# Rescheduling of the chunk pipeline: second half of the uv projection moved into the next turn, router logits and expert order shifted, attention value sum moved fully onto TensorE

A Trainium2 kernel in raw Bass, reviewed for correctness before it was run.

## The reference

~~~python
import numpy as np
import jax
import jax.numpy as jnp
def _softmax(x, axis=-1):
    return jax.nn.softmax(x, axis=axis)
def _gelu(x):
    return jax.nn.gelu(x, approximate=True)
def _silu(x):
    return jax.nn.silu(x)
def _sigmoid(x):
    return jax.nn.sigmoid(x)
def _layernorm(x, axis=-1, eps=1e-05):
    m = jnp.mean(x, axis=axis, keepdims=True)
    v = jnp.var(x, axis=axis, keepdims=True)
    return (x - m) / jnp.sqrt(v + eps)
def _scatter_add(tgt, idx, src, axis=0):
    return tgt.at[idx].add(src)
def _segment_sum(src, seg, n):
    return jax.ops.segment_sum(src, seg, n)
kernel_name = 'mk_early_fusion_embed_d1_tok_img256_r4_d23538'
def setup_inputs(seed: int=0):
    np.random.seed(seed)
    _w = jnp.asarray
    def _rec_inputs():
        import jax
        import jax.numpy as jnp
        _rk = jax.random.key(seed)
        x = -7.10856e-05 + 0.999911 * jax.random.normal(jax.random.fold_in(_rk, 1), (64, 1, 128, 128), jnp.float32)
        x_txt = jax.random.randint(jax.random.fold_in(_rk, 51), (64, 32), 0, 2048, jnp.int32)
        return (x, x_txt)
    x, x_txt = _rec_inputs()
    def _L0_tok_setup():
        import jax, jax.numpy as jnp
        import numpy as np
        INV_SQRT2 = 0.7071067811865476
        def haar_dwt2(x):
            lo = (x[..., ::2] + x[..., 1::2]) * INV_SQRT2
            hi = (x[..., ::2] - x[..., 1::2]) * INV_SQRT2
            cA = (lo[..., ::2, :] + lo[..., 1::2, :]) * INV_SQRT2
            cH = (lo[..., ::2, :] - lo[..., 1::2, :]) * INV_SQRT2
            cV = (hi[..., ::2, :] + hi[..., 1::2, :]) * INV_SQRT2
            cD = (hi[..., ::2, :] - hi[..., 1::2, :]) * INV_SQRT2
            return (cA, (cH, cV, cD))
        def wavedec2_maps(x, levels):
            a = x
            details = []
            for _ in range(levels):
                a, d = haar_dwt2(a)
                details.append(d)
            maps = [a]
            for d in reversed(details):
                maps.extend(d)
            return maps
        key = jax.random.key(seed)
        k1, k2 = jax.random.split(key)
        B, H, W_img = (64, 256, 256)
        x = jax.random.normal(k1, (B, 1, H, W_img), dtype=jnp.float32)
        n_maps = 1 + 3 * 2
        W = jax.random.normal(k2, (n_maps, 64), dtype=jnp.float32) * (1.0 / np.sqrt(n_maps))
        b = jnp.zeros((64,), dtype=jnp.float32)
        return {'x': x, 'W': W, 'b': b}
    _L0_tok_all = _L0_tok_setup()
    _L0_tok_in = {k: v for k, v in _L0_tok_all.items() if k in ('W', 'b')}
    del _L0_tok_all
    def _L0_txt_setup():
        import jax, jax.numpy as jnp
        import numpy as np
        D = 64
        NLEAF = 8
        N_INTERNAL = 7
        N_STRUCT = 2048
        COMP_V = 256
        OP_V = 64
        EPS = 1e-05
        def _layer_norm(x, gamma, beta):
            mu = jnp.mean(x, axis=-1, keepdims=True)
            var = jnp.mean(jnp.square(x - mu), axis=-1, keepdims=True)
            return (x - mu) * jax.lax.rsqrt(var + EPS) * gamma + beta
        key = jax.random.key(seed)
        ks = jax.random.split(key, 8)
        struct_indices = jax.random.randint(ks[0], (32, 512), 0, N_STRUCT)
        leaf_ids = jax.random.randint(ks[1], (N_STRUCT, NLEAF), 0, COMP_V).astype(jnp.int32)
        op_ids = jax.random.randint(ks[2], (N_STRUCT, N_INTERNAL), 0, OP_V).astype(jnp.int32)
        comp_emb = jax.random.normal(ks[3], (COMP_V, D), dtype=jnp.float32)
        op_emb = jax.random.normal(ks[4], (OP_V, D), dtype=jnp.float32)
        W_bin = jax.random.normal(ks[5], (3 * D, D), dtype=jnp.float32) / np.sqrt(3 * D)
        b_bin = jnp.zeros((D,), dtype=jnp.float32)
        gamma = jnp.ones((D,), dtype=jnp.float32)
        beta = jnp.zeros((D,), dtype=jnp.float32)
        return {'struct_indices': struct_indices, 'leaf_ids': leaf_ids, 'op_ids': op_ids, 'comp_emb': comp_emb, 'op_emb': op_emb, 'W_bin': W_bin, 'b_bin': b_bin, 'gamma': gamma, 'beta': beta}
    _L0_txt_all = _L0_txt_setup()
    _L0_txt_in = {k: v for k, v in _L0_txt_all.items() if k in ('leaf_ids', 'op_ids', 'comp_emb', 'op_emb', 'W_bin', 'b_bin', 'gamma', 'beta')}
    del _L0_txt_all
    def _L0_attn_setup():
        import jax, jax.numpy as jnp
        import numpy as np
        KERNEL_SIZE = 3
        DILATIONS = (1, 2, 3)
        def _window(t, dilation, ksize):
            B, N, C = t.shape
            pad = dilation * (ksize - 1) // 2
            tp = jnp.pad(t, ((0, 0), (pad, pad), (0, 0)))
            idx = jnp.arange(N)[:, None] + jnp.arange(ksize)[None, :] * dilation
            return tp[:, idx, :]
        key = jax.random.key(seed)
        k0, k1, k2 = jax.random.split(key, 3)
        B, N, C = (16, 1024, 64)
        x = jax.random.normal(k0, (B, N, C), jnp.float32)
        Wqkv = jax.random.normal(k1, (len(DILATIONS), C, 3 * C), jnp.float32) * 0.02
        Wproj = jax.random.normal(k2, (C, C), jnp.float32) * 0.02
        bproj = jnp.zeros((C,), jnp.float32)
        return {'x': x, 'Wqkv': Wqkv, 'Wproj': Wproj, 'bproj': bproj}
    _L0_attn_all = _L0_attn_setup()
    _L0_attn_in = {k: v for k, v in _L0_attn_all.items() if k in ('Wqkv', 'Wproj', 'bproj')}
    del _L0_attn_all
    def _L0_ffn_setup():
        import jax, jax.numpy as jnp
        import numpy as np
        E = 8
        K = 2
        D = 64
        H = 128
        DOUT = 64
        EPS = 1e-05
        key = jax.random.key(seed)
        ks = jax.random.split(key, 9)
        s = 0.02
        return {'x': jax.random.normal(ks[0], (4, 2048, D), jnp.float32), 'gamma': 1.0 + 0.05 * jax.random.normal(ks[1], (D,), jnp.float32), 'beta': 0.05 * jax.random.normal(ks[2], (D,), jnp.float32), 'Wr': 0.01 * jax.random.normal(ks[3], (D, E), jnp.float32), 'br': jnp.zeros((E,), jnp.float32), 'W1': s * jax.random.normal(ks[4], (E, D, H), jnp.float32), 'b1': s * jax.random.normal(ks[5], (E, H), jnp.float32), 'W2': s * jax.random.normal(ks[6], (E, H, DOUT), jnp.float32), 'b2': s * jax.random.normal(ks[7], (E, DOUT), jnp.float32)}
    _L0_ffn_all = _L0_ffn_setup()
    _L0_ffn_in = {k: v for k, v in _L0_ffn_all.items() if k in ('gamma', 'beta', 'Wr', 'br', 'W1', 'b1', 'W2', 'b2')}
    del _L0_ffn_all
    return {'x': x, 'x_txt': x_txt, 'L0_tok_W': _L0_tok_in['W'], 'L0_tok_b': _L0_tok_in['b'], 'L0_txt_leaf_ids': _L0_txt_in['leaf_ids'], 'L0_txt_op_ids': _L0_txt_in['op_ids'], 'L0_txt_comp_emb': _L0_txt_in['comp_emb'], 'L0_txt_op_emb': _L0_txt_in['op_emb'], 'L0_txt_W_bin': _L0_txt_in['W_bin'], 'L0_txt_b_bin': _L0_txt_in['b_bin'], 'L0_txt_gamma': _L0_txt_in['gamma'], 'L0_txt_beta': _L0_txt_in['beta'], 'L0_attn_Wqkv': _L0_attn_in['Wqkv'], 'L0_attn_Wproj': _L0_attn_in['Wproj'], 'L0_attn_bproj': _L0_attn_in['bproj'], 'L0_ffn_gamma': _L0_ffn_in['gamma'], 'L0_ffn_beta': _L0_ffn_in['beta'], 'L0_ffn_Wr': _L0_ffn_in['Wr'], 'L0_ffn_br': _L0_ffn_in['br'], 'L0_ffn_W1': _L0_ffn_in['W1'], 'L0_ffn_b1': _L0_ffn_in['b1'], 'L0_ffn_W2': _L0_ffn_in['W2'], 'L0_ffn_b2': _L0_ffn_in['b2']}
def reference(x, x_txt, L0_tok_W, L0_tok_b, L0_txt_leaf_ids, L0_txt_op_ids, L0_txt_comp_emb, L0_txt_op_emb, L0_txt_W_bin, L0_txt_b_bin, L0_txt_gamma, L0_txt_beta, L0_attn_Wqkv, L0_attn_Wproj, L0_attn_bproj, L0_ffn_gamma, L0_ffn_beta, L0_ffn_Wr, L0_ffn_br, L0_ffn_W1, L0_ffn_b1, L0_ffn_W2, L0_ffn_b2):
    import jax
    import jax.numpy as jnp
    def _L0_tok_ref(x, W, b):
        import jax, jax.numpy as jnp
        import numpy as np
        INV_SQRT2 = 0.7071067811865476
        def haar_dwt2(x):
            lo = (x[..., ::2] + x[..., 1::2]) * INV_SQRT2
            hi = (x[..., ::2] - x[..., 1::2]) * INV_SQRT2
            cA = (lo[..., ::2, :] + lo[..., 1::2, :]) * INV_SQRT2
            cH = (lo[..., ::2, :] - lo[..., 1::2, :]) * INV_SQRT2
            cV = (hi[..., ::2, :] + hi[..., 1::2, :]) * INV_SQRT2
            cD = (hi[..., ::2, :] - hi[..., 1::2, :]) * INV_SQRT2
            return (cA, (cH, cV, cD))
        def wavedec2_maps(x, levels):
            a = x
            details = []
            for _ in range(levels):
                a, d = haar_dwt2(a)
                details.append(d)
            maps = [a]
            for d in reversed(details):
                maps.extend(d)
            return maps
        imgs = x[:, 0]
        B = imgs.shape[0]
        maps = wavedec2_maps(imgs, 2)
        proc = [jax.image.resize(m, (B, 8, 8), method='bilinear') for m in maps]
        feat = jnp.stack(proc, axis=1)
        feat = feat.reshape(B, feat.shape[1], 64).transpose(0, 2, 1)
        return feat @ W + b
    def _L0_txt_ref(struct_indices, leaf_ids, op_ids, comp_emb, op_emb, W_bin, b_bin, gamma, beta):
        import jax, jax.numpy as jnp
        import numpy as np
        D = 64
        NLEAF = 8
        N_INTERNAL = 7
        N_STRUCT = 2048
        COMP_V = 256
        OP_V = 64
        EPS = 1e-05
        def _layer_norm(x, gamma, beta):
            mu = jnp.mean(x, axis=-1, keepdims=True)
            var = jnp.mean(jnp.square(x - mu), axis=-1, keepdims=True)
            return (x - mu) * jax.lax.rsqrt(var + EPS) * gamma + beta
        h = _layer_norm(comp_emb[leaf_ids], gamma, beta)
        off = 0
        while h.shape[1] > 1:
            n = h.shape[1] // 2
            ops = op_emb[op_ids[:, off:off + n]]
            cat = jnp.concatenate([ops, h[:, 0::2], h[:, 1::2]], axis=-1)
            h = _layer_norm(jnp.einsum('nkc,cd->nkd', cat, W_bin) + b_bin, gamma, beta)
            off += n
        root = h[:, 0]
        out = root[struct_indices]
        mask = (struct_indices > 1)[..., None]
        return jnp.where(mask, out, jnp.zeros((), dtype=out.dtype))
    def _L0_attn_ref(x, Wqkv, Wproj, bproj):
        import jax, jax.numpy as jnp
        import numpy as np
        KERNEL_SIZE = 3
        DILATIONS = (1, 2, 3)
        def _window(t, dilation, ksize):
            B, N, C = t.shape
            pad = dilation * (ksize - 1) // 2
            tp = jnp.pad(t, ((0, 0), (pad, pad), (0, 0)))
            idx = jnp.arange(N)[:, None] + jnp.arange(ksize)[None, :] * dilation
            return tp[:, idx, :]
        B, N, C = x.shape
        scale = C ** (-0.5)
        outs = []
        for i, d in enumerate(DILATIONS):
            qkv = x @ Wqkv[i]
            q, k, v = jnp.split(qkv, 3, axis=-1)
            kw = _window(k, d, KERNEL_SIZE)
            vw = _window(v, d, KERNEL_SIZE)
            logits = jnp.einsum('bnc,bnkc->bnk', q, kw) * scale
            attn = jax.nn.softmax(logits, axis=-1)
            outs.append(jnp.einsum('bnk,bnkc->bnc', attn, vw))
        combined = jnp.mean(jnp.stack(outs, axis=0), axis=0)
        return combined @ Wproj + bproj
    def _L0_ffn_ref(x, gamma, beta, Wr, br, W1, b1, W2, b2):
        import jax, jax.numpy as jnp
        import numpy as np
        E = 8
        K = 2
        D = 64
        H = 128
        DOUT = 64
        EPS = 1e-05
        mu = jnp.mean(x, axis=-1, keepdims=True)
        var = jnp.mean(jnp.square(x - mu), axis=-1, keepdims=True)
        xn = (x - mu) * jax.lax.rsqrt(var + EPS) * gamma + beta
        logits = jnp.einsum('bsd,de->bse', xn, Wr) + br
        top_vals, top_idx = jax.lax.top_k(logits, K)
        w = jax.nn.softmax(top_vals, axis=-1)
        w_full = jnp.einsum('bsk,bske->bse', w, jax.nn.one_hot(top_idx, E, dtype=w.dtype))
        y = jnp.zeros(x.shape[:-1] + (DOUT,), x.dtype)
        for e in range(E):
            h = jax.nn.gelu(jnp.einsum('bsd,dh->bsh', xn, W1[e]) + b1[e], approximate=False)
            y_e = jnp.einsum('bsh,hd->bsd', h, W2[e]) + b2[e]
            y = y + y_e * w_full[..., e, None]
        return y
    h = _L0_tok_ref(x, L0_tok_W, L0_tok_b)
    h = jnp.concatenate([h, _L0_txt_ref(x_txt, L0_txt_leaf_ids, L0_txt_op_ids, L0_txt_comp_emb, L0_txt_op_emb, L0_txt_W_bin, L0_txt_b_bin, L0_txt_gamma, L0_txt_beta)], axis=1)
    h = h + _L0_attn_ref(_layernorm(h, axis=-1), L0_attn_Wqkv, L0_attn_Wproj, L0_attn_bproj)
    h = h + _L0_ffn_ref(_layernorm(h, axis=-1), L0_ffn_gamma, L0_ffn_beta, L0_ffn_Wr, L0_ffn_br, L0_ffn_W1, L0_ffn_b1, L0_ffn_W2, L0_ffn_b2)
    return h
_drawn_inputs = setup_inputs
def setup_inputs(seed=0):
    import zlib
    import numpy as np
    out = dict(_drawn_inputs(seed))
    spreads = {'L0_tok_b': (0.0, 0.1),
     'L0_txt_b_bin': (0.0, 0.1),
     'L0_txt_gamma': (1.0, 0.2),
     'L0_txt_beta': (0.0, 0.1),
     'L0_attn_bproj': (0.0, 0.1),
     'L0_ffn_br': (0.0, 0.272)}
    factors = {'L0_attn_Wqkv': 3.105,
     'L0_attn_Wproj': 3.261,
     'L0_ffn_gamma': 8.0,
     'L0_ffn_beta': 8.0,
     'L0_ffn_Wr': 4.761,
     'L0_ffn_W1': 2.715,
     'L0_ffn_b1': 8.0,
     'L0_ffn_W2': 2.787,
     'L0_ffn_b2': 4.601}
    for name, (base, spread) in spreads.items():
        noise = np.random.default_rng([zlib.crc32(name.encode()), seed]).standard_normal(out[name].shape)
        drawn = base * np.exp(spread * noise) if base else spread * noise
        out[name] = jnp.asarray(drawn.astype(out[name].dtype))
    for name, factor in factors.items():
        out[name] = (out[name] * factor).astype(out[name].dtype)
    return out
~~~

## The kernel before

This version passed the check below.

Parts that the change does not touch are left out, as marked.

~~~python
from contextlib import ExitStack
import numpy as np
import concourse.bass as bass
from concourse import mybir
F32 = mybir.dt.float32
F32R = mybir.dt.float32r
BF16 = mybir.dt.bfloat16
I32 = mybir.dt.int32
U32 = mybir.dt.uint32
ALU = mybir.AluOpType
ACT = mybir.ActivationFunctionType
AX = mybir.AxisListType
P = 128
B = 64
D = 64
NTOK = 96
T = NTOK // 2
TXT_T = 16
CH = 4
NCH = T // CH
HALO = 3
DIL = (1, 2, 3)
ND = 3
KW = 3
EPS = 1e-5
EPS2 = EPS * EPS
IMG = 128
NG = 4
G8 = 8 * NG
NLEAF = 8
NOP = 7
NID = 16
SP = 16
TXT = 2048
VB = 512
NE = 8
HID = 128
NHT = 4
NEG = -1e30
# ... lines 40 to 56 left out
def build(nc, x):
    ctx = ExitStack()
    with ctx:
        def sb(name, shape, dt=F32):
            return ctx.enter_context(nc.sbuf_tensor(name, shape, dt))
        def sem(name):
            return ctx.enter_context(nc.semaphore(name))
        PS = ctx.enter_context(nc.psum_tensor("PS", [P, 8, 512], F32))
# ... lines 65 to 71 left out
        REG = (T + 2 * HALO) * 2 * ND * D
# ... lines 73 to 265 left out
        def apart(eng, s, value, addressed=False):
# ... lines 267 to 270 left out
            eng.wait_ge(s, value)
        def has(k, first, last):
            return not isinstance(k, int) or first <= k <= last
        def upto(k, n):
# ... lines 275 to 280 left out
        def logit_products(eng, k, i):
            u = ap_of(uv[:, bass.ds(k * CH + HALO, 1), D * i:D * i + 1], [[2 * ND * D, CH], [0, KW], [1, D]])
            return eng.tensor_tensor(products(i), u, window(D, zall, k * CH, i, 0), ALU.mult)
        def value_products(eng, k, i):
            a = ap_of(at[:, 0:1, KW * i:KW * i + 1], [[ND * KW, CH], [1, KW], [0, D]])
            return eng.tensor_tensor(products(i), a, window(2 * ND * D, uv, k * CH, i, D * (ND + i)), ALU.mult)
        LOOP = (3, NCH - 3)
        def turns(eng, turn, count=None):
            for k in range(LOOP[0]):
                before = count.value() if count else 0
                turn(k)
            if count:
# ... lines 293 to 299 left out
            if count:
                count.leave(LOOP[1] - LOOP[0])
            for k in range(LOOP[1], NCH + 2):
                turn(k)
        LOG = 2 * ND * D
        def chunk_of(n):
            if isinstance(n, int):
                return NCH - 1 if n == 0 else n - 1
            return n - 1
        @block.sync
        def _(sp):
            sp.dma_start(tok[:, :], x["tok"]).then_inc(ld_tok, 16)
            sp.dma_start(ident[:, :], x["ident"]).then_inc(ld_const, 16)
            sp.dma_start(gt[:, :], x["gt"]).then_inc(ld_const, 16)
            sp.dma_start(iota3[:, :], x["iota3"]).then_inc(ld_const, 16)
# ... lines 315 to 332 left out
            def store(k):
                sp.wait_ge(out_ready, k + 1)
                for h in range(2):
                    sp.dma_start(o[h, :, bass.ds(k * CH, CH), :],
                                 hall[D * h:D * h + D, bass.ds(k * CH, CH), :]).then_inc(stored, 16)
            with sp.Fori(0, NCH) as k:
                store(k)
            sp.wait_ge(stored, 16 * 2 * NCH)
        @block.gpsimd
        def _(pool):
# ... lines 343 to 363 left out
            LV = ((0, 8), (8, 4), (12, 2))
# ... lines 365 to 396 left out
            def weighted(k):
                pool.wait_ge(wf_ready, k + 1)
                if not (isinstance(k, int) and k == 0):
                    pool.wait_ge(out_ready, k)
                for q in range(NE // 2):
# ... lines 402 to 404 left out
                    split = lambda v: v.rearrange("p (t e d) -> p t e d", t=CH, e=2)
                    i = pool.tensor_tensor(split(ysum[:, :] if q == 0 else y), split(y), w, ALU.mult)
                    if q > 0:
                        pool.wait_ge(pw, n_pw.add(i))
# ... lines 409 to 413 left out
            def turn(k):
                if has(k, 0, NCH - 1):
                    if has(k, 1, NCH):
                        pool.wait_ge(av_done, k)
                    pool.wait_ge(uv_saved, upto(k, 2) * CH)
                    apart(pool, zs_ready, upto(k, 3), True)
                    logit_products(pool, k, ND - 1).then_inc(sp_ready, 1)
                if has(k, 2, NCH + 1):
                    weighted(k - 2)
                if has(k, 0, NCH - 4):
                    norm1(k + 3)
                if has(k, 0, NCH - 1):
                    pool.wait_ge(uv_saved, upto(k, 3) * CH)
                    apart(pool, at_ready, k + 1, True)
                    value_products(pool, k, ND - 1).then_inc(apl_ready, 1)
                if has(k, 0, NCH - 1):
                    apart(pool, var2, k + 1)
                    root(r2[:, :], mm2[:, :, 1], 1.0 + EPS, EPS2, CH, rstd2)
                if has(k, 0, NCH - 4):
                    bias(k + 3)
            pool.wait_ge(ld_att, ATT_LOADS * 16)
# ... lines 435 to 441 left out
        def _(act):
# ... lines 443 to 474 left out
            for i in range(6):
                act.wait_ge(emb_done, i + 1)
                parts = P if i < 2 else D
                act.copy(hall[0:parts, 8 * i:8 * i + 8, :],
                         PS[0:parts, i, :].rearrange("p (j d) -> p j d", d=D)).then_inc(emb_saved, 1)
# ... lines 480 to 483 left out
            def spread(v):
                for r in range(NLEAF + NOP):
                    s = r % 3
                    act.wait_ge(bc_done, v * 15 + r + 1)
                    if not (isinstance(v, int) and r < 3):
                        act.wait_ge(bc_used, v * 15 + r - 2)
                    act.copy(bcb[:, s, :], PS[:, s, :]).then_inc(bc_saved, 1)
# ... lines 491 to 493 left out
            def square(g, lv):
                a, n = ((0, 8), (8, 4), (12, 2))[lv]
                act.wait_ge(x_done[lv], g - lv + 1)
                if not (isinstance(g, int) and g - lv < 1):
                    act.wait_ge(ss_done[lv], g - lv)
                if lv == 0:
                    if not (isinstance(g, int) and g == 0):
                        act.wait_ge(z_done[0], g)
                    act.copy(x1s[:, :, :], PS[:, 4, :].rearrange("p (n d) -> p n d", d=D)).then_inc(x1_saved, 1)
                    act.wait_ge(x1_saved, g + 1)
                src = x1s[:, :, :].rearrange("p n d -> p (n d)") if lv == 0 else \
                    (PS[:, 5, 0:256] if lv == 1 else PS[:, 6, 0:128])
                act.activation(sq[:, a:a + n, :], src.rearrange("p (n d) -> p n d", d=D), ACT.Square)\
                    .then_inc(sq_done[lv], 1)
            def save_zt(g, lv):
                act.wait_ge(zt_done[lv], g - lv)
                if lv == 0:
                    act.copy(z1T[:, :, :], PS[:, 0, :].rearrange("p (n q) -> p n q", n=4)).then_inc(zt_saved[0], 1)
                else:
                    act.copy(z2T_[:, :, :], PS[:, 1, 0:256].rearrange("p (n q) -> p n q", n=2)).then_inc(zt_saved[1], 1)
            def text(g, do):
# ... lines 515 to 520 left out
                for lv in (1, 2):
                    if f"x{lv}" in do:
                        square(g, lv)
            text(0, TEXT_STEPS[0])
            text(1, TEXT_STEPS[1])
            with act.Fori(2, 8) as g:
                text(g, TEXT_ALL)
            text(8, TEXT_STEPS[8])
            text(9, TEXT_STEPS[9])
            def save_zT(n):
                act.wait_ge(ztp_done, n + 1)
                if not (isinstance(n, int) and n == 0):
                    act.wait_ge(uv_done, n * CH)
                act.copy(zT[:, :, :], PS[:, 0, :].rearrange("p (t n) -> p t n", t=CH)).then_inc(zT_ready, 1)
            def save_uv(n, some):
                for t in some:
                    act.wait_ge(uv_done, n * CH + t + 1)
                    act.copy(uv[:, bass.ds(chunk_of(n) * CH + HALO + t, 1), :],
                             PS[:, (1, 7)[t % 2], 0:2 * ND * D].unsqueeze(1)).then_inc(uv_saved, 1)
            def norm1(n):
                save_zT(n)
                save_uv(n, range(CH))
            def gelu(k, e):
                act.wait_ge(h_done, k * NE + e + 1)
                if not (isinstance(k, int) and k == 0 and e < NHT):
                    act.wait_ge(y2_done, k * NE + e - NHT + 1)
                act.activation(hT[:, e % NHT, :, :], PS[:, 2 + e % 2, :].rearrange("p (t n) -> p t n", t=CH),
                               ACT.Gelu, bias=b1[:, e:e + 1]).then_inc(h_saved, 1)
            def save_y(k, q):
                act.wait_ge(y2_done, k * NE + 2 * q + 2)
                if not (isinstance(k, int) and k == 0):
                    act.wait_ge(y_used, (k - 1) * (NE // 2) + q + 1)
                act.copy(ybuf[:, q, :], PS[:, 4 + q % 2, :]).then_inc(y_saved, 1)
            def turn(k):
                now, ex_, n1 = has(k, 0, NCH - 1), has(k, 1, NCH), has(k, 0, NCH - 4)
                if ex_:
                    for e in range(3):
                        gelu(k - 1, e)
                if now:
                    act.wait_ge(sm_ready, k + 1)
                    act.activation(ex[:, :, :], lg[:, :, :], ACT.Tanh, scale=0.5).then_inc(ex_ready, 1)
                if ex_:
                    gelu(k - 1, 3)
                    save_y(k - 1, 0)
                    act.wait_ge(dm_ready, k)
                    act.activation(th[:, :], dm[:, :], ACT.Tanh, scale=0.5).then_inc(th_ready, 1)
                    gelu(k - 1, 4)
                    save_y(k - 1, 1)
                    gelu(k - 1, 5)
                if n1:
                    save_zT(k + 3)
                    save_uv(k + 3, (0, 1))
                if ex_:
                    gelu(k - 1, 6)
                    save_y(k - 1, 2)
                if n1:
                    save_uv(k + 3, (2, 3))
                if ex_:
                    gelu(k - 1, 7)
                if now:
                    act.wait_ge(z2tp_done, k + 1)
                    act.copy(z2T[:, :, :], PS[:, 0, :].rearrange("p (t n) -> p t n", t=CH)).then_inc(z2T_ready, 1)
                if ex_:
                    save_y(k - 1, 3)
            norm1(0)
            v0 = ND * D
            act.wait_ge(uv_saved, CH)
            act.copy(uv[D:P, 0:HALO, v0:], uv[0:D, T:T + HALO, v0:])
            norm1(1)
            act.wait_ge(uv_saved, 2 * CH)
            act.copy(uv[0:D, T + HALO:, v0:], uv[D:P, HALO:2 * HALO, v0:]).then_inc(halo_v, 1)
            norm1(2)
            act.wait_ge(ffn_ready, 1)
            turns(act, turn)
        @block.tensor
        def _(pe):
            def mm(out, lhsT, rhs, start, stop):
                return pe.matmul(out, lhsT, rhs, start=start, stop=stop, skip_group_check=True)
            def rows_transformed(q):
                pe.wait_ge(ld_img[q], 16)
                for b in range(16):
                    i = mm(PS[:, q, G8 * b:G8 * b + G8], img[:, 16 * q + b, :], gt[:, :], True, True)
                i.then_inc(o1_done, 1)
            pe.wait_ge(ld_const, 64)
            pe.wait_ge(consts, 1)
            for q in range(3):
                rows_transformed(q)
            pe.wait_ge(zc_ready, 1)
            for c in range(2):
                i = pe.transpose(PS[0:D, 6, P * c:P * c + P], zc[:, c, :], ident[:, :])
            i.then_inc(zct_done, 1)
            pe.wait_ge(wc_ready, 1)
            pe.wait_ge(zct_saved, 1)
            pe.wait_ge(ld_txt, TXT_LOADS * 16)
            for c in range(2):
                mm(PS[:, 5, P * c:P * c + D], zcT[:, c, :], wg[0:D, 0, :], True, True)
                mm(PS[:, 5, P * c + D:P * c + P], zcT[:, c, :], wg[0:D, 2, :], True, True)
            for h in range(2):
                o = PS[D * h:D * h + D, 5, 4 * D:5 * D]
                mm(o, opT[:, :], wall[0:D, 1, :], True, False)
                mm(o, tbc[:, :].to_broadcast([P, D]), wall[:, 0, :], False, False)
                i = mm(o, ones[:, 0:D], wall[0:1, 3, :], False, True)
            i.then_inc(tab_done, 1)
            pe.wait_ge(ld_att, ATT_LOADS * 16)
            for i in range(ND):
                for h in range(2):
                    o = PS[D * h:D * h + D, 7, :]
                    mm(o[:, D * i:D * i + D], wqkvT[:, i, 0, :], wqkvT[:, i, 1, :], True, True)
                    last = mm(o[:, D * (ND + i):D * (ND + i) + D], wqkvT[:, i, 2, :], wproj[:, :], True, True)
            last.then_inc(mv_done, 1)
            rows_transformed(3)
            pe.wait_ge(o1_saved, 4)
            pe.wait_ge(tab_ready, 1)
            for g in range(NG):
                for r in range(8):
                    half, i8_ = (0, r) if r < 6 else (1, r - 6)
                    c = (i8_ % 4) * P + g * G8
                    i = mm(PS[D * half:D * half + D, 4 + i8_ // 4, c:c + G8], o1[:, 8 * g + r, :], gt[:, :], True, True)
            i.then_inc(y_done, 1)
            pe.wait_ge(ya_ready, 1)
            pe.wait_ge(mv_ready, 1)
            for i in range(6):
                n = P if i < 2 else D
                q = i // 4
                c = (i % 4) * P
                last = pe.transpose(PS[0:D, 6 + q, c:c + n],
                                    ya[0:n, 8 * i:8 * i + 8, :].rearrange("p j m -> p (j m)"), ident[0:n, 0:n])
                if i in (3, 5):
                    last.then_inc(yt_done, 1)
            pe.wait_ge(ld_emb, 128)
            for i in range(6):
                if i % 4 == 0:
                    pe.wait_ge(yt_saved, (2, 3)[i // 4])
                n = P if i < 2 else D
                mm(PS[0:n, i, :], yt[:, i, 0:n], wbd[:, :, :].rearrange("p j d -> p (j d)"), True, True)\
                    .then_inc(emb_done, 1)
            pe.wait_ge(ld_ffn, FFN_LOADS * 16)
            for e in range(NE):
                mm(PS[:, 7, e:e + 1], w1[0:D, HID * e:HID * e + HID], fbc[0:D, :], True, True)
            mm(PS[:, 7, NE:2 * NE], fbc[0:D, :].to_broadcast([D, P]), wr[0:D, :], True, False)
            mm(PS[:, 7, NE:2 * NE], ones[:, :], brow[:, :], False, True).then_inc(bias_done, 1)
            pe.wait_ge(idb_ready, 1)
            pe.wait_ge(emb_saved, 6)
# ... lines 664 to 670 left out
            def spread(v):
                for r in range(NLEAF + NOP):
                    if not (isinstance(v, int) and r < 3):
                        apart(pe, bc_saved, v * 15 + r - 2, True)
                    mm(PS[:, r % 3, :], identb[0:NID, r:r + 1].to_broadcast([NID, P]),
                       idsT[:, bass.ds(v * VB, VB)], True, True).then_inc(bc_done, 1)
            spread(0)
            with pe.Fori(1, 4) as v:
                spread(v)
            def text(g, do):
                if "x0" in do:
                    if not (isinstance(g, int) and g == 0):
                        pe.wait_ge(x1_saved, g)
                    for s in range(2):
                        at_ = lambda r: r[:, bass.ds((g * 2 + s) * P, P)]
                        for k in range(4):
                            o = PS[:, 4, D * (4 * s + k):D * (4 * s + k) + D]
                            first = True
                            for side in range(2):
                                for c in range(2):
                                    for part in range(3):
                                        mm(o, at_(onehot[:, 2 * (2 * k + side) + c, :]),
                                           tab[:, part, P * c + D * side:P * c + D * side + D], first, False)
                                        first = False
                            for part in range(2):
                                i = mm(o, at_(onehot_op[:, k, :]), opab[:, part, :], False, part == 1)
                    i.then_inc(x_done[0], 1)
                if "t1" in do:
                    pe.wait_ge(z_done[0], g)
                    for n in range(4):
                        i = pe.transpose(PS[:, 0, P * n:P * n + P],
                                         z1[:, 2 * n:2 * n + 2, :].rearrange("p n d -> p (n d)"), ident[:, :])
                    i.then_inc(zt_done[0], 1)
                if "t2" in do:
                    pe.wait_ge(z_done[1], g - 1)
                    for n in range(2):
                        i = pe.transpose(PS[:, 1, P * n:P * n + P],
                                         z2[:, 2 * n:2 * n + 2, :].rearrange("p n d -> p (n d)"), ident[:, :])
                    i.then_inc(zt_done[1], 1)
                if "x1" in do:
                    pe.wait_ge(zt_saved[0], g)
                    for s in range(2):
                        for k in range(2):
                            n = 2 * s + k
                            o = PS[:, 5, D * n:D * n + D]
                            mm(o, z1T[:, n, :], wg[:, 0, :], True, False)
                            for part in range(2):
                                i = mm(o, onehot_op[:, 4 + k, bass.ds((g * 2 - 2 + s) * P, P)],
                                       opab[:, part, :], False, part == 1)
                    i.then_inc(x_done[1], 1)
                if "x2" in do:
                    pe.wait_ge(zt_saved[1], g - 1)
                    if not (isinstance(g, int) and g == 2):
                        pe.wait_ge(z_done[2], g - 2)
                    for s in range(2):
                        o = PS[:, 6, D * s:D * s + D]
                        mm(o, z2T_[:, s, :], wg[:, 0, :], True, False)
                        for part in range(2):
                            i = mm(o, onehot_op[:, 6, bass.ds((g * 2 - 4 + s) * P, P)], opab[:, part, :], False, part == 1)
                    i.then_inc(x_done[2], 1)
            pe.wait_ge(bc_used, 60)
            text(0, TEXT_STEPS[0])
            text(1, TEXT_STEPS[1])
            with pe.Fori(2, 8) as g:
                text(g, TEXT_ALL)
            text(8, TEXT_STEPS[8])
            text(9, TEXT_STEPS[9])
            def transpose1(n):
                pe.wait_ge(zs_ready, n + 1)
                if not (isinstance(n, int) and n < 4):
                    pe.wait_ge(z2T_ready, n - 3)
                for t in range(CH):
                    i = pe.transpose(PS[:, 0, P * t:P * t + P], zs[:, t, :, :].rearrange("p a d -> p (a d)"), ident[:, :])
                i.then_inc(ztp_done, 1)
            def project(n, some):
                pe.wait_ge(zT_ready, n + 1)
                for t in some:
                    if not (isinstance(n, int) and n == 0 and t < 2):
                        pe.wait_ge(uv_saved, n * CH + t - 1)
                    o = PS[:, (1, 7)[t % 2], 0:2 * ND * D]
                    mm(o, zT[:, t, :], mvh[:, :], True, False)
                    mm(o, zT[:, t, :], mvl[:, :], False, True).then_inc(uv_done, 1)
            def transpose2(k):
                pe.wait_ge(z2s_ready, k + 1)
                for t in range(CH):
                    i = pe.transpose(PS[:, 0, P * t:P * t + P], z2s[:, t, :, :].rearrange("p a d -> p (a d)"), ident[:, :])
                i.then_inc(z2tp_done, 1)
            def logits(k):
                pe.wait_ge(z2T_ready, k + 1)
                if not (isinstance(k, int) and k == 0):
                    pe.wait_ge(lg_used, k)
                for t in range(CH):
                    o = PS[:, 1, LOG + NE * t:LOG + NE * t + NE]
                    mm(o, z2T[:, t, :], wrh[:, :], True, False)
                    i = mm(o, z2T[:, t, :], wrl[:, :], False, True)
                i.then_inc(lg_done, 1)
            def hidden(k, e):
                o = PS[:, 2 + e % 2, :]
                z = z2T[:, :, :].rearrange("p t n -> p (t n)")
                if e < 2 and not (isinstance(k, int) and k == 0):
                    pe.wait_ge(h_saved, k * NE + e - 1)
                mm(o, w1h[:, HID * e:HID * e + HID], z, True, False)
                mm(o, w1l[:, HID * e:HID * e + HID], z, False, True).then_inc(h_done, 1)
            def expert(k, e):
                q = e // 2
                pe.wait_ge(h_saved, k * NE + e + 1)
                if e + 2 < NE:
                    hidden(k, e + 2)
                if e % 2 == 0:
                    if not (isinstance(k, int) and k == 0 and q < 2):
                        pe.wait_ge(y_saved, k * (NE // 2) + q - 1)
                    mm(PS[:, 4 + q % 2, :], onesb[:, :],
                       b2p[:, 2 * D * q:2 * D * q + 2 * D].unsqueeze(1).to_broadcast([96, CH, 2 * D]), True, False)
                for t in range(CH):
                    c = (2 * t + e % 2) * D
                    i = mm(PS[:, 4 + q % 2, c:c + D], hT[:, e % NHT, t, :], w2[:, e, :], False, e % 2 == 1)
                i.then_inc(y2_done, 1)
            def add_values(k):
                o = PS[:, 6, 0:CH * D].rearrange("p (t d) -> p t d", d=D)
                for i in (1, 2):
                    pe.wait_ge((ap_ready, apl_ready)[i - 1], k + 1)
                    for j in range(KW):
                        v = products(i).rearrange("p t k d -> p k t d")[:, j, :, :]
                        last = mm(o, ident[:, :], v, i == 1 and j == 0, i == ND - 1 and j == KW - 1)
                last.then_inc(av_done, 1)
            def turn(k):
                now, ex_, n1 = has(k, 0, NCH - 1), has(k, 1, NCH), has(k, 0, NCH - 4)
                if ex_:
                    logits(k - 1)
                    hidden(k - 1, 0)
                    hidden(k - 1, 1)
                    for e in range(5):
                        expert(k - 1, e)
                if now:
                    add_values(k)
                if n1:
                    transpose1(k + 3)
                    project(k + 3, (0, 1))
                if ex_:
                    for e in range(5, 7):
                        expert(k - 1, e)
                if n1:
                    project(k + 3, (2, 3))
                if now:
                    transpose2(k)
                if ex_:
                    expert(k - 1, 7)
            pe.wait_ge(mv_ready, 1)
            for n in range(3):
                transpose1(n)
                project(n, range(CH))
            pe.wait_ge(ffn_ready, 1)
            turns(pe, turn)
        @block.vector
        def _(dve):
            own = Count(vec)
            def after(t, bare=False, addressed=False):
                (apart(dve, vec, t, addressed) if bare else dve.wait_ge(vec, t))
            dve.memset(wall[:, :, :], 0.0).then_inc(zeroed, 1)
            dve.memset(b2x[:, :], 0.0).then_inc(zeroed, 1)
            dve.memset(wbd[:, :, :], 0.0).then_inc(zeroed, 1)
            dve.memset(ones[:, :], 1.0)
            dve.memset(onesb[:, :], 1.0)
            own.add(dve.memset(opab[D:P, 1, :], 0.0))
            own.add(dve.memset(b2p[:, :], 0.0))
            own.add(dve.memset(ya[:, :, 7:8], 1.0))
            own.add(dve.memset(zall[0:D, 0:HALO, :], 0.0))
            own.add(dve.memset(zall[D:P, T + HALO:, :], 0.0))
            dve.wait_ge(ld_const, 64)
            dve.tensor_copy(identb[:, :], ident[:, :]).then_inc(consts, 1)
            dve.wait_ge(ld_txt, TXT_LOADS * 16)
            for c in range(2):
                t = own.add(dve.bn_stats(stc[:, c, :], comp[:, c, :]))
            after(t)
            for c in range(2):
                i = dve.bn_aggr(mvc[:, c, :], stc[:, c, :])
            i.then_inc(vc_ready, 1)
            t = own.add(dve.tensor_reduce(wsum[:, :], wall[:, :, :], AX.X, ALU.add))
            after(t)
# ... lines 850 to 889 left out
            y = PS[:, 4:6, :].rearrange("p a n -> p (a n)")
            for n, half in ((6, 0), (2, 1)):
                p0 = D * half
                for g2 in range(2):
                    dst = bass.AP(tensor=ya[:, :, :].tensor, offset=ya[p0:p0 + D, 0:1, 2 * g2:2 * g2 + 1].offset,
# ... lines 895 to 925 left out
            def spread(v):
                for r in range(NLEAF + NOP):
                    s = r % 3
                    dve.wait_ge(bc_saved, v * 15 + r + 1)
                    if r < NLEAF:
                        for c in range(2):
                            i = dve.tensor_scalar(onehot[:, 2 * r + c, bass.ds(v * VB, VB)], bcb[:, s, :],
                                                  iota3[:, c:c + 1], None, ALU.is_equal)
                    else:
                        i = dve.tensor_scalar(onehot_op[:, r - NLEAF, bass.ds(v * VB, VB)], bcb[:, s, :],
                                              iota3[:, 2:3], None, ALU.is_equal)
# ... lines 937 to 941 left out
            LV = ((0, 8, 4), (8, 4, 5), (12, 2, 6))
# ... lines 943 to 946 left out
            def scaled(g, lv):
                a, n, bank = LV[lv]
                dve.wait_ge(rt_done[lv], g - lv + 1)
                src = x1s[:, :, :] if lv == 0 else PS[:, bank, 0:n * D].rearrange("p (n d) -> p n d", d=D)
                if lv < 2:
                    z = z1 if lv == 0 else z2
                    if not (isinstance(g, int) and g - lv < 1):
                        dve.wait_ge(zt_done[lv], g - lv)
                    dve.tensor_tensor(z[:, :, :], src, rt[:, a:a + n].unsqueeze(2).to_broadcast([P, n, D]), ALU.mult)\
# ... lines 956 to 995 left out
            def z1_(n):
                c = chunk_of(n)
                dve.wait_ge(rstd1, n + 1)
                if not (isinstance(n, int) and n == 0):
                    dve.wait_ge(ztp_done, n)
                for t_ in range(CH):
# ... lines 1002 to 1006 left out
                t = own.add(dve.tensor_copy(zs[:, :, 0, :].bitcast(F32R), z))
                after(t)
                dve.tensor_tensor(zs[:, :, 1, :], z, zs[:, :, 0, :], ALU.subtract).then_inc(zs_ready, 1)
            def scores(k):
                dve.wait_ge(uv_saved, upto(k, 2) * CH)
                for i in range(ND):
                    if i < ND - 1:
                        after(own.add(logit_products(dve, k, i)))
                    else:
                        dve.wait_ge(sp_ready, k + 1)
                    t = own.add(dve.tensor_reduce(lg[:, :, KW * i:KW * i + KW], products(i), AX.X, ALU.add))
                after(t)
                l3 = lg[:, :, :].rearrange("p t (i k) -> p (t i) k", k=KW)
                t = own.add(dve.tensor_reduce(mx[:, :], l3, AX.X, ALU.max))
                after(t)
                dve.tensor_tensor(l3, l3, mx[:, :].unsqueeze(2).to_broadcast([P, CH * ND, KW]), ALU.subtract)\
                    .then_inc(sm_ready, 1)
            def attend(k):
                dve.wait_ge(ex_ready, k + 1)
                e3 = ex[:, :, :].rearrange("p t (i k) -> p (t i) k", k=KW)
                a3 = at[:, :, :].rearrange("p t (i k) -> p (t i) k", k=KW)
                t = own.add(dve.tensor_scalar(at[:, :, :], ex[:, :, :], -1.0, 1.0, ALU.mult, ALU.add))
                after(t)
                t = own.add(dve.reciprocal(at[:, :, :], at[:, :, :]))
                after(t)
                t = own.add(dve.scalar_tensor_tensor(ex[:, :, :], ex[:, :, :], 1.0, at[:, :, :], ALU.add, ALU.mult))
                after(t)
                t = own.add(dve.tensor_reduce(sm[:, :], e3, AX.X, ALU.add))
                after(t)
                t = own.add(dve.reciprocal(rs[:, :], sm[:, :]))
                after(t)
                dve.tensor_tensor(a3, e3, rs[:, :].unsqueeze(2).to_broadcast([P, CH * ND, KW]), ALU.mult)\
                    .then_inc(at_ready, 1)
                dve.wait_ge(at_ready, k + 1)
                dve.wait_ge(uv_saved, upto(k, 3) * CH)
                for i in range(ND - 1):
                    t = own.add(value_products(dve, k, i))
                after(t)
                half = prod[:, CH * KW * D:2 * CH * KW * D]
                dve.tensor_tensor(half, half, prod[:, 0:CH * KW * D], ALU.add).then_inc(ap_ready, 1)
            def stats2(k):
                dve.wait_ge(hb_ready, upto(k, 2))
                dve.wait_ge(av_done, k + 1)
                h = hall[:, tiles(k), :]
                t = own.add(dve.tensor_tensor(h, h, PS[:, 6, 0:CH * D].rearrange("p (t d) -> p t d", d=D), ALU.add))
                after(t, True, True)
                for t_ in range(CH):
                    t = own.add(dve.bn_stats(st2[:, t_, :], hall[:, bass.ds(k * CH + t_, 1), :].squeeze(1)))
                after(t, True)
                for t_ in range(CH):
                    i = dve.bn_aggr(mm2[:, t_, :], st2[:, t_, :])
                i.then_inc(var2, 1)
            def z2_(k):
                dve.wait_ge(rstd2, k + 1)
                if not (isinstance(k, int) and k == 0):
                    dve.wait_ge(z2tp_done, k)
                for t_ in range(CH):
                    t = own.add(dve.tensor_scalar(z32[:, t_, :], hall[:, bass.ds(k * CH + t_, 1), :].squeeze(1),
                                                  mm2[:, t_, 0:1], r2[:, t_:t_ + 1], ALU.subtract, ALU.mult))
                after(t)
                t = own.add(dve.tensor_copy(z2s[:, :, 0, :].bitcast(F32R), z32[:, :, :]))
                after(t)
                dve.tensor_tensor(z2s[:, :, 1, :], z32[:, :, :], z2s[:, :, 0, :], ALU.subtract).then_inc(z2s_ready, 1)
            def top2(k):
                dve.wait_ge(lg_done, k + 1)
                t = own.base + own.n
                dve.tensor_tensor(rl[:, :, :], PS[:, 1, LOG:LOG + CH * NE].rearrange("p (t e) -> p t e", e=NE),
                                  br[:, :].unsqueeze(1).to_broadcast([P, CH, NE]), ALU.add).then_inc(lg_used, 1)
                apart(dve, lg_used, k + 1)
                for t_ in range(CH):
                    t = own.add(dve.max(v8[:, t_, :], rl[:, t_, :]))
                after(t)
                dve.tensor_tensor(dm[:, :], v8[:, :, 1], v8[:, :, 0], ALU.subtract).then_inc(dm_ready, 1)
                for t_ in range(CH):
                    t = own.add(dve.max_index(i8[:, t_, :], v8[:, t_, :], rl[:, t_, :]))
                after(t)
# ... lines 1083 to 1087 left out
            def weights(k):
# ... lines 1089 to 1094 left out
                after(t)
                if not (isinstance(k, int) and k == 0):
                    dve.wait_ge(y_used, k * (NE // 2))
                dve.tensor_tensor(wf[:, :, :], se1[:, :, :], se2[:, :, :], ALU.add).then_inc(wf_ready, 1)
# ... lines 1099 to 1119 left out
            def turn(k):
                now, ex_ = has(k, 0, NCH - 1), has(k, 1, NCH)
                if now:
                    scores(k)
                if ex_:
                    top2(k - 1)
                if has(k, 0, NCH - 4):
                    stats1(k + 3)
                if now:
                    attend(k)
                if has(k, 0, NCH - 4):
                    z1_(k + 3)
                if ex_:
                    weights(k - 1)
                if now:
                    stats2(k)
                if has(k, 2, NCH + 1):
                    combine(k - 2)
                if now:
                    z2_(k)
            turns(dve, turn, own)
TXT_LOADS = 12
ATT_LOADS = 3
FFN_LOADS = 11
TEXT_ALL = ("t1", "t2", "x0", "x1", "x2")
TEXT_STEPS = {0: ("x0",), 1: ("t1", "x0", "x1"), 8: ("t1", "t2", "x1", "x2"), 9: ("t2", "x2")}
# ... lines 1146 to 1160 left out
def kernel(x, x_txt, L0_tok_W, L0_tok_b, L0_txt_leaf_ids, L0_txt_op_ids, L0_txt_comp_emb, L0_txt_op_emb,
# ... lines 1162 to 1165 left out
    A = np.asarray
    cat = np.concatenate
    leaf, op = A(L0_txt_leaf_ids), A(L0_txt_op_ids)
    arrays = {
# ... lines 1170 to 1179 left out
        "w2": A(L0_ffn_W2).transpose(1, 0, 2), "b2": A(L0_ffn_b2).reshape(-1),
        "ident": np.eye(P, dtype=np.float32), "gt": operators(),
        "iota3": np.stack([np.arange(P), np.arange(P) + P, np.arange(P) % D], 1).astype(np.float32),
        "iota8": np.tile(np.arange(NE, dtype=np.float32), (P, 1)),
# ... lines 1184 to 1186 left out
    tensors = {n: nc.dram_tensor(f"in_{n}", a.shape, mybir.dt.from_np(a.dtype), kind="ExternalInput").ap()
               for n, a in arrays.items()}
    tensors["out"] = nc.dram_tensor("out_0", (B, NTOK, D), F32, kind="ExternalOutput").ap()
# ... lines 1190 to 1193 left out
~~~

## The change

The change shortens the critical path of each turn. The last two uv projections of a chunk are put off to the start of the next turn, where they fill TensorE's wait for the first Gelu results, and the first hidden-layer products are issued before the router logits. The VectorE add that merged two of the three dilations' value products is dropped. TensorE instead sums all three product blocks through identity matmuls in PSUM, and `ap_ready` now counts each of VectorE's two blocks as it is finished.

~~~diff
--- before.py
+++ after.py
@@ -553,10 +553,14 @@
                 act.copy(ybuf[:, q, :], PS[:, 4 + q % 2, :]).then_inc(y_saved, 1)
             def turn(k):
                 now, ex_, n1 = has(k, 0, NCH - 1), has(k, 1, NCH), has(k, 0, NCH - 4)
                 if ex_:
-                    for e in range(3):
-                        gelu(k - 1, e)
+                    gelu(k - 1, 0)
+                    gelu(k - 1, 1)
+                if has(k, 1, NCH - 3):
+                    save_uv(k + 2, (2, 3))
+                if ex_:
+                    gelu(k - 1, 2)
                 if now:
                     act.wait_ge(sm_ready, k + 1)
                     act.activation(ex[:, :, :], lg[:, :, :], ACT.Tanh, scale=0.5).then_inc(ex_ready, 1)
                 if ex_:
@@ -572,11 +576,8 @@
                     save_uv(k + 3, (0, 1))
                 if ex_:
                     gelu(k - 1, 6)
                     save_y(k - 1, 2)
-                if n1:
-                    save_uv(k + 3, (2, 3))
-                if ex_:
                     gelu(k - 1, 7)
                 if now:
                     act.wait_ge(z2tp_done, k + 1)
                     act.copy(z2T[:, :, :], PS[:, 0, :].rearrange("p (t n) -> p t n", t=CH)).then_inc(z2T_ready, 1)
@@ -755,9 +756,8 @@
                 for t in range(CH):
                     i = pe.transpose(PS[:, 0, P * t:P * t + P], z2s[:, t, :, :].rearrange("p a d -> p (a d)"), ident[:, :])
                 i.then_inc(z2tp_done, 1)
             def logits(k):
-                pe.wait_ge(z2T_ready, k + 1)
                 if not (isinstance(k, int) and k == 0):
                     pe.wait_ge(lg_used, k)
                 for t in range(CH):
                     o = PS[:, 1, LOG + NE * t:LOG + NE * t + NE]
@@ -786,32 +786,37 @@
                     i = mm(PS[:, 4 + q % 2, c:c + D], hT[:, e % NHT, t, :], w2[:, e, :], False, e % 2 == 1)
                 i.then_inc(y2_done, 1)
             def add_values(k):
                 o = PS[:, 6, 0:CH * D].rearrange("p (t d) -> p t d", d=D)
-                for i in (1, 2):
-                    pe.wait_ge((ap_ready, apl_ready)[i - 1], k + 1)
+                for i in range(ND):
+                    if i < ND - 1:
+                        pe.wait_ge(ap_ready, k * (ND - 1) + i + 1)
+                    else:
+                        pe.wait_ge(apl_ready, k + 1)
                     for j in range(KW):
                         v = products(i).rearrange("p t k d -> p k t d")[:, j, :, :]
-                        last = mm(o, ident[:, :], v, i == 1 and j == 0, i == ND - 1 and j == KW - 1)
+                        last = mm(o, ident[:, :], v, i + j == 0, i == ND - 1 and j == KW - 1)
                 last.then_inc(av_done, 1)
             def turn(k):
                 now, ex_, n1 = has(k, 0, NCH - 1), has(k, 1, NCH), has(k, 0, NCH - 4)
                 if ex_:
-                    logits(k - 1)
+                    pe.wait_ge(z2T_ready, k)
                     hidden(k - 1, 0)
                     hidden(k - 1, 1)
-                    for e in range(5):
+                if has(k, 1, NCH - 3):
+                    project(k + 2, (2, 3))
+                if ex_:
+                    logits(k - 1)
+                    for e in range(4):
                         expert(k - 1, e)
                 if now:
                     add_values(k)
                 if n1:
                     transpose1(k + 3)
                     project(k + 3, (0, 1))
                 if ex_:
-                    for e in range(5, 7):
+                    for e in range(4, 7):
                         expert(k - 1, e)
-                if n1:
-                    project(k + 3, (2, 3))
                 if now:
                     transpose2(k)
                 if ex_:
                     expert(k - 1, 7)
@@ -1039,12 +1044,9 @@
                     .then_inc(at_ready, 1)
                 dve.wait_ge(at_ready, k + 1)
                 dve.wait_ge(uv_saved, upto(k, 3) * CH)
                 for i in range(ND - 1):
-                    t = own.add(value_products(dve, k, i))
-                after(t)
-                half = prod[:, CH * KW * D:2 * CH * KW * D]
-                dve.tensor_tensor(half, half, prod[:, 0:CH * KW * D], ALU.add).then_inc(ap_ready, 1)
+                    value_products(dve, k, i).then_inc(ap_ready, 1)
             def stats2(k):
                 dve.wait_ge(hb_ready, upto(k, 2))
                 dve.wait_ge(av_done, k + 1)
                 h = hall[:, tiles(k), :]
~~~

## The check

The check is the build for the chip, then a run in the instruction-level simulator with its race detector on. The run must end, and the outputs must be finite and agree with the reference within bounds. The ways it can end:

A. it passes
B. a data race: two accesses to the same memory (SBUF, PSUM or DRAM) that nothing orders, a PSUM bank conflict among them
C. a semaphore race: a wait that different increments can meet, or an increment or clear that is not ordered with a wait and can change what the wait sees
D. deadlock or hang: instructions wait on each other for ever, whether the build finds the cycle, the simulator stops, or the run times out
E. NaN or inf turns up in an output or on the way
F. wrong values: finite, but they differ from the reference by more than the check allows
G. a read of memory that was never written or still holds another tile's data, or an access out of bounds
H. the build refuses the kernel: no space, an operand or instruction that the hardware rules do not allow, or a check of the builder such as low-precision accumulation
I. the chip stops the program with an error

## The review, before the run

NCH is 12 and CH is 4. Turns run k = 0..13, with k = 3..8 in the dynamic loop.

**Coverage of the moved projections: safe.** `has(k, 1, NCH - 3)` with `project(k + 2, (2, 3))` covers n = 3..11, as `project(k + 3, (2, 3))` did for k = 0..8. ScalarE uses the same guard for `save_uv`. In turn 1, `uv_done` goes from 14 to 16. The products for t=2 and t=3 wait for `uv_saved` 13 and 14, both reached in turn 0.

**`zT` reuse: safe.** `save_zT(k+3)` waits for `uv_done` at (k+3)*4. That includes the late half of chunk k+2, issued earlier in the same TensorE turn.

**Bank 0: safe.** `transpose1` still waits for `z2T_ready` at n-3. `transpose2(k)` still follows `project(k+3, (0,1))`, which waited for `zT_ready`.

**`z2T`: safe.** The wait moved to the head of the turn as `pe.wait_ge(z2T_ready, k)`. Logits and hidden 0..7 all precede `transpose2(k)`, so the next copy comes after them.

**`ap_ready`: safe.** There are two increments per turn, and the waits are 2k+1 and 2k+2. Products 0 and 1 are next overwritten in `scores(k+1)`, after `stats2(k)` has waited for `av_done` k+1. GpSimd waits for `av_done` before it rewrites block 2. The start flag `i + j == 0` opens bank 6 once and nine products accumulate there. Dropping the `vec` ticks exposes nothing visible, because earlier waits in `attend` cover all older ticks.

**Halo of uv: safe.** `value_products(k)` reads up to token 2 of n = k+2. It still waits for `upto(k, 3) * CH`, now reached early in turn k.

**Deadlock: none found.** Experts 0..3 supply hidden 5 and four `y2_done`. That is what `gelu(k-1,5)` and `save_y(k-1,1)` need before `save_zT(k+3)`. Expert 4 needs only gelu 4 and `save_y(k-1,0)`. `attend(k)` needs the late `save_uv`, which sits ahead of the Tanh on ScalarE and depends on nothing from VectorE in turn k.

**Bank 1: not closed.** The even uv products use `PS[:, (1, 7)[t % 2], 0:2 * ND * D]`, so t=2 lands in bank 1, columns 0..383. The logits use `PS[:, 1, LOG + NE * t:...]`, which is bank 1, columns 384..415, on the same 128 partitions.

Before the change, `logits(k-1)` began with `z2T_ready` k. ScalarE raised that after `save_uv(k+2, (2, 3))` in its own order, so the bank had been drained.

Now TensorE issues `project(k + 2, (2, 3))` and then `logits(k - 1)` straight after it. The only wait inside `logits` is `lg_used`, raised by `top2(k-2)` in the previous turn. For `logits(0)` there is no wait at all.

The t=3 product waits for `uv_saved` n*CH+2, which means t=0 and t=1 only. ScalarE's copy of t=2 needs `uv_done` n*CH+3 and sits behind two Gelus. Nothing orders that read of bank 1 against the logits' write to bank 1.

The next wait that would cover it, `uv_saved` at (k+3)*4-1, comes only in `project(k+3, (0,1))`. `top2(k-1)` on VectorE also reads bank 1 after `lg_done`, unordered with the same ScalarE copy.

The columns are disjoint, so no bytes are lost by address. However, the Trainium skill's PSUM page says that two engines in one bank and quadrant collide even at disjoint columns, reads against reads included. The rest of the kernel keeps to whole banks: `yt_done` is raised only at i = 3 and 5, and uv alternates banks 1 and 7.

Accumulation flags are safe, since each start/stop pair in bank 1 completes before the next opens. Shapes, dtypes and numerics of the nine-term identity sum match the form already used for blocks 1 and 2.

The place that deserves least trust is `logits(k - 1)` directly after the deferred projection. The remaining doubt is whether the detector works by bank or only by byte.

A 0.19, B 0.73, C 0.01, D 0.03, E 0.01, F 0.01, G 0.01, H 0.01, I 0.00

Forecast: B

## The result

The version failed with a data race.

~~~text
PsumBankConflict: PSUM bank conflict (core 0): Activation READ(PS) and the earlier PE WRITE(PS) both use PSUM bank 1, partitions 0-31, and nothing orders them: the earlier instruction is PE instruction #1379 and engine Activation is only synchronized with PE instructions through #1369. Two engines may not access one 2048-byte PSUM bank within the same 32-partition quadrant at the same time, reads included and whether or not their bytes overlap (here partitions 0-127 on PE and 0-127 on Activation): the bank is one single-ported RAM per partition and the hardware does not arbitrate. On trn2 the NEFF runs to completion and NRT reports TRAINIUM_NC_ERROR_TYPE_PSUM_COLLISION (NRT_EXEC_COMPLETED_WITH_ERR, code 1004), a colliding read can return corrupted data and a colliding Activation or DVE write is mostly dropped; measured for every pairing of a PE write, an Activation read or write and a DVE read or write in one block, clean across quadrants and across banks. Order the two with a semaphore wait, or put them on different banks. (neuron-cc's scheduler fences such pairs, in a pass concourse does not run; Tile serializes the accesses to each PSUM bank.)
Prior Instruction I-2527 :  PE Matmult out=[dt.float32@PS_set+920:[[4096, 128], [1, 8]]] in=[dt.float32r@wrl_set:[[8, 128], [1, 8]], dt.float32r@z2T_set+384:[[512, 128], [1, 128]]] start_tensor_calc=False stop_tensor_calc=True tile_size=(128, 128) tile_position=(0, 0)  update:S[lg_done]++1
Current Instruction I-945 : ACT TensorCopy wait:S[uv_done]>=15 out=[dt.float32@reg_set+4992:[[20736, 128], [1, 384]]] in=[dt.float32@PS_set+512:[[4096, 128], [1, 384]]]  update:S[uv_saved]++1
~~~

## The repair

A later version passed the same check. Against the failing version:

~~~diff
--- before.py
+++ after.py
@@ -295,19 +295,19 @@
                 first = count.start
             with eng.Fori(*LOOP) as k:
                 if count:
                     count.base = (k - LOOP[0]) * per + first
                 turn(k)
             if count:
                 count.leave(LOOP[1] - LOOP[0])
             for k in range(LOOP[1], NCH + 2):
                 turn(k)
-        LOG = 2 * ND * D
+        LOG = CH * D
         def chunk_of(n):
             if isinstance(n, int):
                 return NCH - 1 if n == 0 else n - 1
             return n - 1
         @block.sync
         def _(sp):
             sp.dma_start(tok[:, :], x["tok"]).then_inc(ld_tok, 16)
             sp.dma_start(ident[:, :], x["ident"]).then_inc(ld_const, 16)
             sp.dma_start(gt[:, :], x["gt"]).then_inc(ld_const, 16)
@@ -754,19 +754,19 @@
             def transpose2(k):
                 pe.wait_ge(z2s_ready, k + 1)
                 for t in range(CH):
                     i = pe.transpose(PS[:, 0, P * t:P * t + P], z2s[:, t, :, :].rearrange("p a d -> p (a d)"), ident[:, :])
                 i.then_inc(z2tp_done, 1)
             def logits(k):
                 if not (isinstance(k, int) and k == 0):
                     pe.wait_ge(lg_used, k)
                 for t in range(CH):
-                    o = PS[:, 1, LOG + NE * t:LOG + NE * t + NE]
+                    o = PS[:, 6, LOG + NE * t:LOG + NE * t + NE]
                     mm(o, z2T[:, t, :], wrh[:, :], True, False)
                     i = mm(o, z2T[:, t, :], wrl[:, :], False, True)
                 i.then_inc(lg_done, 1)
             def hidden(k, e):
                 o = PS[:, 2 + e % 2, :]
                 z = z2T[:, :, :].rearrange("p t n -> p (t n)")
                 if e < 2 and not (isinstance(k, int) and k == 0):
                     pe.wait_ge(h_saved, k * NE + e - 1)
                 mm(o, w1h[:, HID * e:HID * e + HID], z, True, False)
@@ -1066,19 +1066,19 @@
                     t = own.add(dve.tensor_scalar(z32[:, t_, :], hall[:, bass.ds(k * CH + t_, 1), :].squeeze(1),
                                                   mm2[:, t_, 0:1], r2[:, t_:t_ + 1], ALU.subtract, ALU.mult))
                 after(t)
                 t = own.add(dve.tensor_copy(z2s[:, :, 0, :].bitcast(F32R), z32[:, :, :]))
                 after(t)
                 dve.tensor_tensor(z2s[:, :, 1, :], z32[:, :, :], z2s[:, :, 0, :], ALU.subtract).then_inc(z2s_ready, 1)
             def top2(k):
                 dve.wait_ge(lg_done, k + 1)
                 t = own.base + own.n
-                dve.tensor_tensor(rl[:, :, :], PS[:, 1, LOG:LOG + CH * NE].rearrange("p (t e) -> p t e", e=NE),
+                dve.tensor_tensor(rl[:, :, :], PS[:, 6, LOG:LOG + CH * NE].rearrange("p (t e) -> p t e", e=NE),
                                   br[:, :].unsqueeze(1).to_broadcast([P, CH, NE]), ALU.add).then_inc(lg_used, 1)
                 apart(dve, lg_used, k + 1)
                 for t_ in range(CH):
                     t = own.add(dve.max(v8[:, t_, :], rl[:, t_, :]))
                 after(t)
                 dve.tensor_tensor(dm[:, :], v8[:, :, 1], v8[:, :, 0], ALU.subtract).then_inc(dm_ready, 1)
                 for t_ in range(CH):
                     t = own.add(dve.max_index(i8[:, t_, :], v8[:, t_, :], rl[:, t_, :]))
                 after(t)
~~~

## Which parts matter

Each of these was run through the same check:

- only the part of the repair at lines 304 to 304 (from `LOG = 2 * ND * D`) of the failing version: failed with a data race, as before
- only the part of the repair at lines 763 to 763 (from `o = PS[:, 1, LOG + NE * t:LOG + NE * t + NE]`) of the failing version: failed with a data race ("PsumBankConflict: PSUM bank conflict (core 0): DVE READ(PS) and the earlier Activation READ(PS) both use PSUM bank 1, partitions 0-31, and nothing orders them: the earlier instruction is Activation instruction #174 and engine DVE is only synchronized with Activation instructions through #171. Two engines may not access one 2048-byte PSUM bank within the same 32-partition quadrant at the same time, reads included and whether or not their bytes overlap (here partitions 0-127 on Activation and 0-127 on DVE): the bank is one single-ported RAM per partition a")
- only the part of the repair at lines 1075 to 1075 (from `dve.tensor_tensor(rl[:, :, :], PS[:, 1, LOG:LOG + CH * NE].rearrange("`) of the failing version: failed with a data race, as before
- the repair without its part at lines 304 to 304 (from `LOG = 2 * ND * D`) of the failing version: passed the check
- the repair without its part at lines 763 to 763 (from `o = PS[:, 1, LOG + NE * t:LOG + NE * t + NE]`) of the failing version: failed with a data race, as before
- the repair without its part at lines 1075 to 1075 (from `dve.tensor_tensor(rl[:, :, :], PS[:, 1, LOG:LOG + CH * NE].rearrange("`) of the failing version: failed with a data race ("PsumBankConflict: PSUM bank conflict (core 0): DVE READ(PS) and the earlier Activation READ(PS) both use PSUM bank 1, partitions 0-31, and nothing orders them: the earlier instruction is Activation instruction #174 and engine DVE is only synchronized with Activation instructions through #171. Two engines may not access one 2048-byte PSUM bank within the same 32-partition quadrant at the same time, reads included and whether or not their bytes overlap (here partitions 0-127 on Activation and 0-127 on DVE): the bank is one single-ported RAM per partition a")

## Why

**The two accesses.** The printed ACT copy waits for `S[uv_done]>=15` and reads `PS_set+512` with 384 columns. A bank is 512 floats, so this is bank 1, columns 0..383. `save_uv` waits for `n * CH + t + 1`, and with CH = 4 the value 15 means n = 3, t = 2. That is `save_uv(k + 2, (2, 3))` in turn 1.

The PE matmul writes `PS_set+920`. 920 − 512 = 408 = 384 + 8·3, which is bank 1 and the t = 3 slice of `PS[:, 1, LOG + NE * t:LOG + NE * t + NE]`. It stops a group and raises `lg_done`, so it is the last matmul of a `logits` call. It must be `logits(0)`. `logits(1)` stands in turn 2 behind `z2T_ready` 2, and ScalarE raises that after the copy in question.

**Why nothing orders them.** In turn 1 TensorE runs `project(k + 2, (2, 3))` and then `logits(k - 1)`. The t = 3 product waits for `uv_saved` 3·4 + 3 − 1 = 14, which counts t = 0 and t = 1 only. `logits(0)` has no wait at all. In later turns it has only `lg_used`, raised by `top2` one turn earlier.

ScalarE's wait for `uv_done` 15 orders its copy after the second t = 2 matmul and nothing later. Two matmuls follow for t = 3 and eight for the logits, ten in all. This fits the message: synchronized "through #1369", conflict at "#1379".

Before the change, `logits` began with `pe.wait_ge(z2T_ready, k + 1)`. ScalarE raised that count after `save_uv(k + 3, (2, 3))` of the same turn, so bank 1 was already drained. The wait now stands at the head of TensorE's turn, but the copy moved into the following turn, after that count. The same wait therefore no longer covers the copy.

**The second pair.** `top2` read the logits from bank 1 on VectorE after `lg_done`, which says nothing about ScalarE's copy. Two partial runs report "DVE READ(PS) and the earlier Activation READ(PS)" on bank 1. In both, TensorE writes its logits to bank 6 while VectorE still reads bank 1. The code shows the same missing order in the failing version, where the PE pair was the one reported.

**The repair.** Two lines carry it: the output in `logits` and the input in `top2`, both moved from bank 1 to bank 6. Each is needed, since dropping either one fails. `LOG = CH * D` is not needed, since the repair without it passed. Columns 384..415 of bank 6 are as free as 256..287, because the value sum uses only 0..255.

This is a cure. The uv copy and the logits no longer share a RAM, and the bank 6 neighbours are ordered:
- `logits(k-1)` follows the wait for `z2T_ready` k. ScalarE raises that after `transpose2(k-1)`, which waited for `z2s_ready`, which VectorE raises after `stats2(k-1)` has read bank 6.
- `add_values(k)` waits for `ap_ready` from `attend(k)`, which VectorE runs after `top2(k-1)`.

The `ap_ready` recount, the nine-product sum and the expert order remain in the passing version and have no part in the fault.

**Not settled.** Each failing run shown reports a single conflict, so the later turns are argued from the code. No run tried keeping bank 1 with an added wait on `uv_saved` before the logits.

## On a chip

Yes, it could do harm wherever the accesses overlap in time. The Trainium skill's PSUM page and the tool message both say that such a pair in one bank and quadrant raises a collision error with status 1004, even at disjoint columns, and that a colliding read can return wrong data, here in the uv values. Whether these two would meet in the same cycles on a chip is not shown.

## The review in hindsight

The review was right, and it named both the pair and the bank. The deciding step was to ask what the moved wait had covered: "ScalarE raised that after `save_uv(k+2, (2, 3))` in its own order, so the bank had been drained." It then showed that no remaining wait does this: "The t=3 product waits for `uv_saved` n*CH+2, which means t=0 and t=1 only."

It also predicted the VectorE reader: "`top2(k-1)` on VectorE also reads bank 1 after `lg_done`, unordered with the same ScalarE copy." Two partial runs later reported that pair.

Its remaining doubt, whether the detector works by bank or by byte, is settled by the message: "whether or not their bytes overlap". One detail is off without touching the forecast: the next wait that covers the copy is not the one in `project(k+3, (0,1))` but the earlier `h_saved` wait in `expert(k-1, 2)`, since `gelu(k - 1, 2)` follows `save_uv` on ScalarE. It too comes after the logits.

## What to carry to other kernels

When a producer and its drain are moved later in a pipeline, list every wait that had ordered that drain by position alone. A semaphore raised after the drain in one engine's program order stops covering it once the drain moves past the increment, even if the wait itself moves earlier.
Check PSUM by bank and 32-partition quadrant, not by columns alone: the write and the read of a small result placed in the spare columns of a busy bank need ordering against every other engine's reads and writes there. When moving such a result to another bank, move the writer and the reader together, and check the new neighbours' order and any accumulation group open there as well.
